# A change to a kernel

A Trainium2 kernel in raw Bass. Each change is traced through the code before it is run; then its result is given, and at the end why.

## The inputs

From the reference program:

~~~python
kernel_name = 'mk_gnn_resnorm_d2_gnn_r8_2baa54'
~~~

The reference program's inputs, by name, type and shape:

~~~text
x: float32 [12500, 128]
src: int32 [412500]
dst: int32 [412500]
edge_attr_4: float32 [412500, 4]
edge_attr_64: float32 [412500, 64]
node_vec1: float32 [12500, 1]
L0_gnn_W1: float32 [128, 128]
L0_gnn_b1: float32 [128]
L0_gnn_W2: float32 [128, 128]
L0_gnn_b2: float32 [128]
L1_gnn_W_sc0: float32 [32, 32]
L1_gnn_W_sc1: float32 [32, 32]
L1_gnn_W_l1_0: float32 [32, 32]
L1_gnn_W_l1_1: float32 [32, 32]
L1_gnn_W_fc1: float32 [64, 64]
L1_gnn_W_fc2: float32 [64, 128]
L1_gnn_W_l2_A0: float32 [32, 32]
L1_gnn_W_l2_B0: float32 [32, 32]
L1_gnn_W_l2_C1: float32 [32, 32]
L1_gnn_W_l2_D1: float32 [32, 32]
L1_gnn_W_l3_A: float32 [32, 1]
L1_gnn_W_l3_B: float32 [32, 1]
~~~

## The kernel

This version passes the check below. Parts that the changes do not touch are left out, as marked.

~~~python
from contextlib import ExitStack
import numpy as np
import concourse.bass as bass
from concourse import mybir
from concourse.alu_op_type import AluOpType as ALU
ACT = mybir.ActivationFunctionType
AX = mybir.AxisListType
F32 = mybir.dt.float32
BF16 = mybir.dt.bfloat16
I32 = mybir.dt.int32
I16 = mybir.dt.int16
F16 = mybir.dt.float16
U8 = mybir.dt.uint8
F32R = mybir.dt.float32r
P = 128
N = 12500
E = 412500
D = 128
MUL = 32
ES = 64
NB = -(-N // P)
# ... lines 22 to 24 left out
NG = -(-E // GE)
SLOTS = 8
FAR = 1 << 14
TC = -(-NG // P)
QB = 4
WIDE = P // 2
LAST = (NB + 1) * P - WIDE
NQ = (NB - 1) // QB
# ... lines 33 to 36 left out
HI = NB
# ... lines 38 to 47 left out
SG = 88
EDGE = SPARSE - SLOT
PAIRS = -(-(NB - FIRST) // 2)
THIN = -(-FIRST // 2)
STEPS_OF_N = 3
# ... lines 53 to 61 left out
BLK = 2 * P
assert JG * OWN == NB and WIDE == SLOT and E % STEP == 0 and P % BATCH == 0 and BATCH % UNIT == 0
PART = 10
SPAN = 2 * BLK
NSPAN = -(-PAIRS // 2)
HCH = 7
NHC = HI // HCH
XSLOTS = 2
# ... lines 70 to 72 left out
LEADING = -4096
PAIR = 2
# ... lines 75 to 140 left out
def later(g, n):
    return not isinstance(g, int) or g >= n
# ... lines 143 to 149 left out
        self.engine, self.table = engine, table
# ... lines 151 to 159 left out
class Constants:
    def __init__(self, nc, ctx, c, w):
        self.c, self.w, self.n_loads = c, w, 0
        def sb(name, shape, dt=F32):
            return ctx.enter_context(nc.sbuf_tensor(name, shape, dt))
# ... lines 165 to 183 left out
        self.cleared = sem("weights_cleared")
        self.made = sem("masks_made")
# ... lines 186 to 190 left out
    def load(self, sp):
# ... lines 192 to 207 left out
        for k in range(3):
            rows = slice(MUL * (k + 1), MUL * (k + 2))
# ... lines 210 to 220 left out
    def make_masks(self, dve):
# ... lines 222 to 229 left out
        dve.tensor_scalar(self.vec_hit[:], self.vec_i[:], 0.0, None, ALU.is_equal).then_inc(self.made, 1)
        dve.tensor_scalar(self.quad_ge[:], self.quad_i[:], 0.0, None, ALU.is_ge).then_inc(self.made, 1)
        dve.wait_ge(self.made, 4)
        dve.tensor_scalar(c.ident[:], c.iota[:], self.col[:, 0:1], None, ALU.is_equal)
        dve.tensor_reduce(self.vec_mask[:], self.vec_hit[:], AX.X, ALU.add).then_inc(self.made, 1)
        dve.scalar_tensor_tensor(self.quad_mask[:], self.quad_i[:], float(MUL), self.quad_ge[:],
                                 ALU.is_lt, ALU.mult).then_inc(self.made, 1)
    def scale_weights(self, dve):
        c = self.c
        dve.wait_ge(self.made, 6)
# ... lines 240 to 257 left out
class BoundsTable:
    def __init__(self, nc, ctx, c, dst_groups, bounds_dram, base_dram):
        self.nc = nc
        self.c, self.dst_groups, self.bounds_dram, self.base_dram = c, dst_groups, bounds_dram, base_dram
        def sb(name, shape, dt=F32):
            return ctx.enter_context(nc.sbuf_tensor(name, shape, dt))
        def sem(name):
            c.past_semaphores.append(ctx.enter_context(nc.semaphore(name)))
# ... lines 266 to 279 left out
    def store(self, sp):
        c = self.c
        sp.wait_ge(self.step, 6)
        with self.nc.allow_non_contiguous_dma(reason="a table of a few numbers per partition"):
            sp.dma_start(self.bounds_dram.rearrange("(c p) e -> p c e", p=P), self.bounds[:]).then_inc(self.moved, 16)
# ... lines 285 to 303 left out
def find_rows(nc, c, w, coarse, fine, dst_groups, node_vec, bounds_dram, base_dram, row_i, own):
    ctx = ExitStack()
    with ctx:
        def sem(n):
            c.past_semaphores.append(ctx.enter_context(nc.semaphore("w_" + n)))
# ... lines 309 to 313 left out
        def sb(n, shape, dt=F32):
            return ctx.enter_context(nc.sbuf_tensor("w_" + n, shape, dt))
# ... lines 316 to 332 left out
        landed, iotas, made, past_ready, past_used, quad_ready, rows_ready = [
            sem(n) for n in ("landed", "iotas", "made", "past_ready", "past_used", "quad_ready", "rows_ready")]
        vec_cleared, vec_landed, vec_ready = [sem(n) for n in ("vec_cleared", "vec_landed", "vec_ready")]
        with nc.Block() as block:
# ... lines 337 to 359 left out
            def _(dve):
# ... lines 361 to 367 left out
                dve.tensor_copy(marks_f[:], marks_i[:]).then_inc(made, 1)
                dve.wait_ge(made, 1)
# ... lines 370 to 376 left out
                dve.tensor_scalar(quad_f[:], quads[:, 0:JG], float(COARSE), None, ALU.mult).then_inc(made, 1)
# ... lines 378 to 380 left out
                for half in range(2):
                    js = slice(half * HALF, (half + 1) * HALF)
                    dve.wait_ge(near_landed[half], 16 * HALF)
                    dve.tensor_copy(near_f[:, js], near_i[:, js]).then_inc(made, 1)
                    dve.wait_ge(made, 3 + 3 * half)
# ... lines 386 to 390 left out
                    last.then_inc(made, 1)
                    dve.wait_ge(made, 4 + 3 * half)
                    dve.tensor_reduce(near[:, js], near_lt[:, js], AX.X, ALU.add).then_inc(made, 1)
                dve.wait_ge(made, 8)
                dve.tensor_tensor(row_i[:].rearrange("p (j k) -> p j k", k=OWN), near[:],
                                  quad_f[:, :, None].to_broadcast([P, JG, OWN]), ALU.add).then_inc(rows_ready, 1)
# ... lines 397 to 399 left out
            def _(pe):
# ... lines 401 to 406 left out
                pe.wait_ge(consts.made, 6)
                pe.wait_ge(vec_landed, 32)
                pe.transpose(vec_turned[:, 0:NB], vec_rows[:], c.ident[0:NB, 0:NB]).then_inc(vec_ready, 1)
def count_edges(nc, c, pairs_of_edges, first_edges, row_i, own, degree_dram, degree_rows, a_dram):
    ctx = ExitStack()
    with ctx:
        def sb(n, shape, dt=F32):
            return ctx.enter_context(nc.sbuf_tensor("a_" + n, shape, dt))
        def sem(n):
            c.past_semaphores.append(ctx.enter_context(nc.semaphore("a_" + n)))
# ... lines 417 to 457 left out
        iotas, tables, taken, chain, split, turned_ready, kept, hot_ready, unit_summed, unit_kept, unit_over = [
            sem(n) for n in ("iotas", "tables", "taken", "chain", "split", "turned_ready", "kept", "hot_ready",
                             "unit_summed", "unit_kept", "unit_over")]
        degree_ready, total_ready, all_ready, made, degree_stored = [
            sem(n) for n in ("degree_ready", "total_ready", "all_ready", "made", "degree_stored")]
# ... lines 463 to 477 left out
        with nc.Block() as block:
# ... lines 479 to 503 left out
            def _(sp):
                sp.dma_start(first_dst[:].rearrange("p g t -> p (g t)"), first_edges[:, SG * T:]
                             ).then_inc(first_landed, 16)
                sp.dma_start(c.first_src[:], first_edges[:, 0:SG * T]).then_inc(first_landed, 16)
# ... lines 508 to 515 left out
            def _(dve):
# ... lines 517 to 524 left out
                dve.tensor_scalar(shift[:], upper[:], float(HI), float(MISS), ALU.mult, ALU.add).then_inc(tables, 1)
# ... lines 526 to 573 left out
                def split_pair(m):
# ... lines 575 to 581 left out
                    dve.tensor_scalar(lo_i[:, b], of[:, :, :, 0], P - 1, None, ALU.bitwise_and).then_inc(chain, 1)
# ... lines 583 to 606 left out
                for m in range(PAIRS):
                    dve.wait_ge(kept, m + 1)
# ... lines 609 to 626 left out
                dve.tensor_scalar(all_right[:], turned[:, 0, 0:1], float(E), None, ALU.is_equal).then_inc(made, 1)
                dve.wait_ge(made, 1)
                dve.scalar_tensor_tensor(c.ok[:], turned[:, 0, 1:2], 0.0, all_right[:], ALU.is_equal, ALU.mult
                                         ).then_inc(made, 1)
                dve.wait_ge(made, 2)
                dve.tensor_scalar(c.ok_far[:], c.ok[:], float(4 * FAR), None, ALU.mult)
                dve.tensor_scalar(slow[:], c.ok[:], float(1 - NG), float(NG), ALU.mult, ALU.add).then_inc(made, 1)
                dve.wait_ge(made, 3)
                dve.tensor_copy(c.slow_groups[:], slow[0:1, :])
                dve.wait_ge(unit_over, ALL)
                dve.tensor_reduce(c.out_degree[:], over_d[:, 0:HI * UNIT].rearrange("p (h d) -> p h d", d=UNIT),
                                  AX.X, ALU.add).then_inc(made, 1)
                dve.wait_ge(src_summed, SG)
                dve.wait_ge(made, 4)
                dve.tensor_tensor(c.out_degree[:], c.out_degree[:], over_src, ALU.add)
            @block.tensor
            def _(pe):
                def turn(m):
                    pe.wait_ge(chain, (m + 1) * LINKS)
                    pe.wait_ge(split, m + 1)
                    if m >= 1:
                        pe.wait_ge(kept, m)
# ... lines 649 to 668 left out
                for u in range(ALL):
# ... lines 670 to 686 left out
                    if at == UNITS_OF // 2 and m == PAIRS - 1:
                        pe.wait_ge(total_ready, 2)
                        pe.wait_ge(kept, PAIRS)
# ... lines 690 to 694 left out
            def _(act):
                def keep(m):
# ... lines 697 to 700 left out
                    act.activation(key_pair[:, m % 3], turned[:, 1, 0:P, None].to_broadcast([P, P, 2]), ACT.Identity,
                                   bias=shift[:, 0:1]).then_inc(kept, 1)
# ... lines 703 to 717 left out
def norm_degrees(nc, c, edges, degree_rows):
    ctx = ExitStack()
    with ctx:
        def sb(n, shape, dt=F32):
            return ctx.enter_context(nc.sbuf_tensor("s_" + n, shape, dt))
        def sem(n):
            return ctx.enter_context(nc.semaphore("s_" + n))
# ... lines 725 to 745 left out
        with nc.Block() as block:
            @block.sync
            def _(sp):
                with groups(sp, "sp") as g:
                    sp.wait_ge(group_past, sp.snap(g + 1))
                    sp.dma_start(ends[:], edges[bass.ds(g, 1)].rearrange("a p e -> p (a e)")).then_inc(ends_landed, 16)
# ... lines 752 to 756 left out
            def _(dve):
# ... lines 758 to 762 left out
                with groups(dve, "dve") as g:
# ... lines 764 to 773 left out
                    dve.tensor_tensor(hi[:], hi[:], far[:, None, :].to_broadcast([P, 2, T]), ALU.add).then_inc(chain, 1)
# ... lines 775 to 782 left out
                    dve.tensor_tensor(degree[:], degree[:], counts[:, :, 0:HI], ALU.add).then_inc(group_past, 1)
# ... lines 784 to 786 left out
                dve.reciprocal(c.dout[:], root[:, 0])
                dve.reciprocal(c.din[:], root[:, 1]).then_inc(done, 1)
                dve.wait_ge(done, 3)
                dve.tensor_tensor(c.dinout[:], c.din[:], c.dout[:], ALU.mult)
            @block.tensor
            def _(pe):
                pe.transpose(turned[:, 0:NB], degree_rows[:], c.ident[0:NB, 0:NB]).then_inc(turned_ready, 1)
                with groups(pe, "pe") as g:
                    pe.wait_ge(hot_ready, pe.snap(g + 1))
                    for k in range(2):
                        for t in range(T):
                            mm = pe.matmul(counts[:, k, 0:HI], hot_lo[:, k, t, :], hot_hi[:, k, t, :], start=t == 0,
                                           stop=t == T - 1)
                    mm.then_inc(counts_ready, 1)
            @block.scalar
# ... lines 802 to 808 stand in the diff
            return ctx.enter_context(nc.sbuf_tensor(f"{name}_{n}", shape, dt))
        def sem(n):
            return ctx.enter_context(nc.semaphore(f"{name}_{n}"))
        early = sb("early", [P, (XSLOTS + 1) * HCH * D])
        x = early[:, 0:XSLOTS * HCH * D].rearrange("p (s h d) -> p s h d", s=XSLOTS, h=HCH)
# ... lines 814 to 820 stand in the diff
        few = ctx.enter_context(nc.psum_tensor(f"{name}_few", [P, 512], F32))
        ends = sb("ends", [P, 2 * T], I32)
        bounds = sb("bounds", [1, 2], I32)
        rel = sb("rel", [P, T])
        rest_rows = rows_of_group[:, SG % 2]
# ... lines 826 to 831 left out
        x_landed = [sem(f"x_landed{i}") for i in range(XSLOTS)]
        raw_landed = [sem(f"raw_landed{i}") for i in range(ASLOTS)]
        kept = [sem(f"x_kept{i}") for i in range(XSLOTS)] if scaled is not None else []
        cleared, ready, lead_ready, part0, part1, sums_kept = [
            sem(n) for n in ("cleared", "ready", "lead_ready", "part0", "part1", "sums_kept")]
        act_wide, dve_wide, act_used, dve_used = [sem(n) for n in ("act_wide", "dve_wide", "act_used", "dve_used")]
        flat = acc[:].rearrange("p b n -> p (b n)")
        by_own = flat[:, 0:NB * P].rearrange("p (j q k) -> p j k q", q=P, k=OWN)
        def rows(dram, i):
            full = HCH if i < NHC - 1 else HCH - 1
            r0 = i * HCH * P
            out = [(slice(0, P), slice(0, full), dram[r0:r0 + full * P, :].rearrange("(s p) d -> p s d", p=P))]
            if full < HCH:
                out.append((slice(0, TAIL), slice(full, HCH),
                            dram[N - TAIL:N, :].rearrange("(s p) d -> p s d", s=1)))
            return out
        def rows_of_slot(i):
            return sum(16 * len(rows(table, j)) for j in range(i % XSLOTS, i + 1, XSLOTS))
        def groups(engine, label):
            count = engine.alloc_register(f"{name}_{label}_groups")
            engine.load(count, c.slow_groups[0:1, 0:1])
            return engine.Fori(0, count)
# ... lines 854 to 863 stand in the diff
            slot = (2 * n + unit // 2) % USLOTS
            k = blocks_of(n // NHC)
            return (wide[unit % 2][:, slot, 0:h].rearrange("p h (b d) -> p b h d", b=2)[:, 0:k],
                    raw[:, n % ASLOTS, 0:k, h0:h0 + h, :])
# ... lines 868 to 876 stand in the diff
                    if q >= 2:
                        pool.wait_ge(few_ready, q - 1)
                    for t in range(T):
                        pool.indirect_dma_start(
                            out=rows_of_group[:, q % 2, t], out_offset=None, in_=table_of_rows,
                            in_offset=bass.IndirectOffsetOnAxis(ap=c.first_src[:, q * T + t:q * T + t + 1], axis=0),
                        ).then_inc(landed[q % 2], 16)
                landed_reg = pool.alloc_register(f"{name}_pool_landed")
                with groups(pool, "pool") as g:
                    due = worked_out(pool, landed_reg, g * 32 + 32)
                    pool.wait_ge(few_ready, SG - 1)
                    pool.wait_ge(ends_landed, due)
                    for t in range(T):
                        pool.indirect_dma_start(
                            out=rest_rows[:, t, :], out_offset=None, in_=table_of_rows,
                            in_offset=bass.IndirectOffsetOnAxis(ap=ends[:, t:t + 1], axis=0),
                        ).then_inc(rest_landed, 16)
            @block.sync
            def _(sp):
                def load_x(i):
# ... lines 897 to 904 stand in the diff
                        sp.dma_start(x[p, slot, s], of).then_inc(x_landed[slot], 16)
                def load_a(n):
                    span, i = divmod(n, NHC)
                    some, b, k = a_dram[2 * span // PART], 2 * span % PART, blocks_of(span)
# ... lines 909 to 911 left out
                    sp.dma_start(
                        raw[:, n % ASLOTS, 0:k].rearrange("p b h d -> p b (h d)"),
                        some[b:b + k, :, i * HCH * BLK:(i + 1) * HCH * BLK].rearrange("b p e -> p b e")
                    ).then_inc(raw_landed[n % ASLOTS], 16)
                if scaled is not None:
# ... lines 917 to 923 stand in the diff
                    for i in range(NHC - XSLOTS, NHC):
                        sp.wait_ge(kept[i % XSLOTS], rows_of_slot(i))
                with groups(sp, "sp") as g:
                    sp.wait_ge(group_past, sp.snap(g + 1))
                    sp.dma_start(ends[:], edges[bass.ds(g, 1)].rearrange("a p e -> p (a e)")).then_inc(ends_landed, 16)
                    sp.dma_start(bounds[:], bounds_dram[bass.ds(g, 1), :]).then_inc(ends_landed, 16)
            @block.scalar
# ... lines 931 to 940 stand in the diff
                def keep(s):
                    act.wait_ge(dve_used, 2 * (s + 1) * NHC)
                    first = FIRST + 4 * s
                    g, past = first, min(first + 2 * blocks_of(s), NB)
                    while g < past:
                        j, k = divmod(g, OWN)
                        some = min(past - g, OWN - k)
                        at = (g - first) * P
                        mul = act.activation(by_own[:, j, k:k + some],
                                             sums[s % 2][:, at:at + some * P].rearrange("p (k q) -> p k q", q=P),
                                             ACT.Copy, scale=c.ok[:, 0:1])
# ... lines 952 to 958 stand in the diff
                        unit = 2 * n + k
                        if unit >= USLOTS:
                            act.wait_ge(act_used, unit - (USLOTS - 1))
                        to, of = widen(n, 2 * k)
                        act.activation(to, of, ACT.Copy).then_inc(act_wide, 1)
                    if n >= NHC and n % NHC == 1:
                        keep(n // NHC - 1)
                keep(NSPAN - 1)
            @block.vector
            def _(dve):
                if scaled is not None:
                    for i in range(2):
                        dve.wait_ge(c.counts_stored[i], 16 * ((PAIRS - i + 1) // 2))
                dve.memset(flat[:, NB * P:(NB + 1) * P], 0.0)
                dve.memset(flat[:, 0:SPARSE], 0.0)
# ... lines 974 to 980 stand in the diff
                        dve.wait_ge(few_ready, q)
                    dve.tensor_tensor(hot, c.iota[:, None, 0:WIDE].to_broadcast([P, T, WIDE]),
                                      c.first_rel[:, q * T:(q + 1) * T, None].to_broadcast([P, T, WIDE]),
                                      ALU.is_equal).then_inc(hot_ready, 1)
                def add_few(q):
                    if q % T == 0:
                        dve.load(near, c.first_at[0:1, q:q + T])
                    there = bass.ds(dve.snap(near[q % T], min_val=0, max_val=EDGE), WIDE)
# ... lines 989 to 992 left out
                                             ALU.mult, ALU.add).then_inc(few_added, 1)
                def scale(i):
                    slot = i % XSLOTS
# ... lines 996 to 1014 stand in the diff
                    dve.tensor_scalar(lead, x[:, i % XSLOTS].bitcast(I32), LEADING, None, ALU.bitwise_and
                                      ).then_inc(lead_ready, 1)
                def take_rest(i):
# ... lines 1018 to 1026 stand in the diff
                        take_rest(n)
                    dve.wait_ge(raw_landed[n % ASLOTS], n // ASLOTS * 16 + 16)
                    for k in range(2):
                        unit = 2 * n + k
                        if unit >= USLOTS:
                            dve.wait_ge(dve_used, unit - (USLOTS - 1))
                        to, of = widen(n, 2 * k + 1)
                        dve.tensor_copy(to, of).then_inc(dve_wide, 1)
                    q = group_after(n)
                    if q is not None:
# ... lines 1037 to 1039 left out
                add_few(SG - 1)
# ... lines 1041 to 1045 left out
                with groups(dve, "dve") as g:
                    dve.wait_ge(ends_landed, dve.snap(g * 32 + 32))
                    dve.tensor_scalar(rel[:], ends[:, T:2 * T], c.base[:, bass.ds(g, 1)], c.ok_far[:, 0:1],
                                      ALU.subtract, ALU.add).then_inc(rel_ready, 1)
                    dve.reg_add(rels, rels, 1)
                    dve.load([first, past], bounds[0:1, :])
                    with dve.Fori(first, past, WIDE) as at:
                        dve.wait_ge(few_ready, SG)
# ... lines 1054 to 1062 left out
                        dve.wait_ge(sums_kept, NSPAN)
                        dve.wait_ge(few_added, SG)
# ... lines 1065 to 1070 left out
            def _(pe):
# ... lines 1072 to 1078 left out
                                       start=t == 0, stop=t == T - 1)
                    mm.then_inc(few_ready, 1)
                for s in range(NSPAN):
                    if s >= 2:
# ... lines 1083 to 1089 stand in the diff
                        for unit, k in enumerate(UNITS):
                            due = 2 * n + unit // 2
                            pe.wait_ge((act_wide, dve_wide)[unit % 2], due + 1)
                            for j in range(k):
                                for part in range(2):
                                    cols = blocks_of(s) * BLK
                                    mm = pe.matmul(sums[s % 2][:, 0:cols], parts[:, part, h],
                                                   wide[unit % 2][:, due % USLOTS, j, 0:cols],
                                                   start=h == 0 and part == 0, stop=h == HI - 1 and part == 1)
                                h += 1
                            mm.then_inc((act_used, dve_used)[unit % 2], 1)
                        if n >= 1 and group_after(n - 1) is not None:
# ... lines 1102 to 1106 left out
                with groups(pe, "pe") as g:
                    rows_due = pe.snap(g * (16 * T) + 16 * T)
                    bounds_due = worked_out(pe, bounds_reg, g * 32 + 32)
                    pe.wait_ge(few_ready, SG)
                    pe.wait_ge(ends_landed, bounds_due)
                    pe.load([first, past], bounds[0:1, :])
                    with pe.Fori(first, past, WIDE):
                        pe.wait_ge(rest_landed, rows_due)
                        pe.wait_ge(rest_hot_ready, visits)
                        for t in range(T):
                            mm = pe.matmul(rest_sums[:, 0:WIDE], rest_rows[:, t, :], hot[:, t, :], start=t == 0,
# ... lines 1118 to 1132 stand in the diff
            def _(pool):
                def body(i, b, blocks):
                    if later(i, 2):
                        pool.wait_ge(made, i - 1)
                    k = len(blocks)
                    pool.tensor_tensor(bias[:, b, 0:k], c.b1[:, None, :].to_broadcast([P, k, D]),
                                       c.dout[:, bass.ds(i * QB, k), None].to_broadcast([P, k, D]),
                                       ALU.mult).then_inc(bias_ready, 1)
                node_steps(pool, body)
            @block.scalar
            def _(act):
                def body(i, b, blocks):
                    if later(i, 2):
# ... lines 1146 to 1152 stand in the diff
                    pe.wait_ge(agg_ready, i + 1)
                    if later(i, 2):
                        pe.wait_ge(made, i - 1)
                    for j, n in enumerate(blocks):
                        mm = pe.matmul(prod[b][0:n, j, :], agg[:, b, j, 0:n], c.w1[:], start=True, stop=True)
                    mm.then_inc(prod_ready, 1)
                node_steps(pe, body)
            @block.vector
            def _(dve):
# ... lines 1162 to 1167 stand in the diff
                        last = dve.scalar_tensor_tensor(out[0:n, b, j], prod[b][0:n, j, :],
# ... lines 1169 to 1174 stand in the diff
                def body(i, b, blocks):
                    sp.wait_ge(made, i + 1)
                    for p, s, rows in rows_of(table, i, blocks):
                        sp.dma_start(rows, out[p, b, s]).then_inc(stored[b], 16)
# ... lines 1179 to 1181 left out
def stores_of(b):
    steps = (NQ - b + 1) // 2
    return steps + (NB - NQ * QB if NQ % 2 == b else 0)
class Norm:
    def __init__(self, nc, ctx, name):
        sb = lambda n, shape: ctx.enter_context(nc.sbuf_tensor(name + n, shape, F32))
        self.stats = sb("stats", [P, QB, 6])
        self.mean_var = sb("mean_var", [P, 2, QB, 2])
        self.root = sb("root", [P, 2, QB])
        self.rstd = sb("rstd", [P, 2, QB])
        self.shift = sb("shift", [P, 2, QB])
# ... lines 1193 to 1226 left out
    def apply_scaled(self, act, y, out, i, b, blocks):
        act.wait_ge(self.shift_ready, i + 1)
        for j, n in enumerate(blocks):
            last = act.activation(out[0:n, j], y[0:n, j], ACT.Identity, bias=self.shift[0:n, b, j:j + 1],
                                  scale=self.rstd[0:n, b, j:j + 1])
# ... lines 1232 to 1238 left out
def second_nodes(nc, c, x, acc, x1_dram, table):
    ctx = ExitStack()
    with ctx:
        def sb(n, shape):
            return ctx.enter_context(nc.sbuf_tensor("n2_" + n, shape, F32))
        def sem(n):
            return ctx.enter_context(nc.semaphore("n2_" + n))
# ... lines 1246 to 1256 left out
        agg_ready, prod_ready, xb_ready, y_ready, x1_ready, turned_ready, x1t_ready, both_ready, feat_ready, tail = [
            sem(n) for n in ("agg_ready", "prod_ready", "xb_ready", "y_ready", "x1_ready", "turned_ready",
# ... lines 1259 to 1263 left out
        with nc.Block() as block:
            @block.sync
            def _(sp):
                def load(i, slot, blocks):
                    if later(i, AHEAD):
                        sp.wait_ge(xb_ready, i - (AHEAD - 1))
                    for p, sl, rows in rows_of(x, i, blocks):
                        sp.dma_start(xin[p, slot, sl], rows).then_inc(tail if blocks[-1] < P else landed[slot], 16)
                def store_x1(i, slot, blocks):
                    b = slot % 2
                    sp.wait_ge(x1_ready, i + 1)
                    for p, sl, rows in rows_of(x1_dram, i, blocks):
                        sp.dma_start(rows, x1[p, b, sl]).then_inc(x1_stored[b], 16)
                def store_features(i, slot, blocks):
                    b = slot % 2
                    sp.wait_ge(feat_ready, i + 1)
                    for p, sl, rows in rows_of(table, i, blocks):
                        sp.dma_start(rows, feat[p, b, sl]).then_inc(feat_stored[b], 16)
# ... lines 1282 to 1286 left out
            def _(act):
                act.wait_ge(s.set_up, 1)
                def stage_sums(i, b, blocks):
                    if later(i, 2):
                        act.wait_ge(prod_ready, i - 1)
                    act.activation(agg[:, b, 0:len(blocks)], acc[:, bass.ds(i * QB, len(blocks)), :], ACT.Copy
                                   ).then_inc(agg_ready, 1)
# ... lines 1294 to 1299 left out
                def scale_features(i, b, blocks):
# ... lines 1301 to 1303 left out
                    for j, n in enumerate(blocks):
                        last = act.activation(feat[0:n, b, j], both[b][0:n, j, :], ACT.Copy,
                                              scale=c.node_vec[0:n, bass.ds(i * QB + j, 1)])
# ... lines 1307 to 1310 left out
            def _(pe):
                def convolve(i, b, blocks):
                    pe.wait_ge(agg_ready, i + 1)
# ... lines 1314 to 1317 left out
                    mm.then_inc(prod_ready, 1)
# ... lines 1319 to 1354 left out
            def _(dve):
                dve.memset(turned[:], 0.0)
                s.clear(dve)
                def residual(i, b, blocks):
                    dve.wait_ge(xb_ready, i + 1)
                    dve.wait_ge(prod_ready, i + 1)
# ... lines 1361 to 1377 left out
def product_edges(nc, c, table, edges, attr, scalars, acc, x1_dram, out_dram, bounds_dram):
    ctx = ExitStack()
    with ctx:
        def sb(n, shape, dt=F32):
            return ctx.enter_context(nc.sbuf_tensor("t_" + n, shape, dt))
        def ps(n, shape=(P, 512)):
            return ctx.enter_context(nc.psum_tensor("t_" + n, list(shape), F32))
        def sem(n):
            return ctx.enter_context(nc.semaphore("t_" + n))
# ... lines 1387 to 1390 left out
        rows = sb("rows", [P, SLOTS, T, D])
# ... lines 1392 to 1429 left out
        groups_past, cleared, rel_ready, hot_ready, sums_ready, sums_added = [
            sem(n) for n in ("groups_past", "cleared", "rel_ready", "hot_ready", "sums_ready", "sums_added")]
# ... lines 1432 to 1434 left out
        nodes_landed, agg_ready, bank_ready, conv_ready, args_ready, trig_ready, y_ready, var_ready, root_ready, shift_ready = [
            sem(n) for n in ("nodes_landed", "agg_ready", "bank_ready", "conv_ready", "args_ready", "trig_ready", "y_ready",
# ... lines 1437 to 1462 left out
        with nc.Block() as block:
            @block.sync
            def _(sp):
# ... lines 1466 to 1468 left out
                def load_nodes(i, n, blocks):
                    if later(n, 1):
                        sp.wait_ge(mixed, n * MIXED)
                    parts = node_rows(x1_dram, i, blocks)
                    for p, sl, rows_ in parts:
                        sp.dma_start(x1[p, sl], rows_).then_inc(nodes_landed, 16 * PAIR // len(parts))
# ... lines 1475 to 1495 left out
                nth = last_steps(sp, "sp", load_nodes)
# ... lines 1497 to 1517 left out
            def _(act):
                def hide(g):
# ... lines 1520 to 1522 left out
                    act.activation(hidden[:], layer1[:], ACT.Silu, scale=0.125).then_inc(hidden_ready, 1)
# ... lines 1524 to 1544 left out
                def keep_skip(i, n, blocks):
# ... lines 1546 to 1548 left out
                    for j, k in enumerate(blocks):
                        last = act.activation(skip[0:k, j], turned[0:k, j], ACT.Copy,
                                              scale=c.node_vec[0:k, bass.ds(i * PAIR + j, 1)])
# ... lines 1552 to 1558 left out
                def normalise(i, n, blocks):
# ... lines 1560 to 1562 left out
                    for j, k in enumerate(blocks):
                        last = act.activation(out[0:k, j], y[0:k, j], ACT.Identity, bias=shift[0:k, j:j + 1],
                                              scale=rstd[0:k, j:j + 1])
                    last.then_inc(out_ready, 1)
                    act.wait_ge(out_ready, n + 1)
                    parts = node_rows(out_dram, i, blocks)
                    for p, sl, rows_ in parts:
                        act.dma_start(rows_, out[p, sl]).then_inc(out_stored, 32 // len(parts))
# ... lines 1571 to 1599 left out
            def _(pe):
# ... lines 1601 to 1622 left out
                def convolve(i, n, blocks):
                    pe.wait_ge(agg_ready, n + 1)
# ... lines 1625 to 1689 left out
            def _(dve):
# ... lines 1691 to 1695 left out
                dve.memset(y[:], 0.0).then_inc(cleared, 1)
                dve.wait_ge(cleared, 1)
                dve.tensor_copy(columns, c.iota[:, 0:WIDE]).then_inc(cleared, 1)
# ... lines 1699 to 1707 left out
                dve.wait_ge(cleared, 2)
# ... lines 1709 to 1764 left out
                def take_sums(i, n):
                    if later(n, 1):
                        dve.wait_ge(bank_ready, n)
                    dve.tensor_copy(agg[:], acc[:, :, bass.ds(i * PAIR, PAIR), :]).then_inc(agg_ready, 1)
# ... lines 1769 to 1784 left out
                def mix_nodes(i, n, blocks):
                    due = worked_out(dve, nodes_reg, n + 1)
                    dve.wait_ge(cleared, 2)
# ... lines 1788 to 1807 left out
                    dve.wait_ge(cleared, 2)
# ... lines 1809 to 1823 left out
                def body(g, slot, r, i):
# ... lines 1825 to 1828 left out
                    dve.tensor_scalar(rel[:], ends[:, slot, T:2 * T], c.base[:, bass.ds(g, 1)], None,
                                      ALU.subtract).then_inc(rel_ready, 1)
                    dve.reg_add(rels, rels, 1)
                    with dve.Fori(first, past, WIDE) as at:
                        to = dve.snap(side, min_val=0, max_val=1)
# ... lines 1834 to 1858 left out
                dve.wait_ge(cleared, 2)
                dve.wait_ge(sums_added, visits)
                last_steps(dve, "dve", step)
def gnn_kernel(nc, x, edges, first_edges, pairs_of_edges, coarse, fine, dst_groups, attr, scalars, node_vec, w, out):
    def dram(name, shape, dt=F32):
        return nc.dram_tensor(name, shape, dt, kind="Internal").ap()
    bounds_dram = dram("bounds_dram", [TC * P, 2], I32)
    base_dram = dram("base_dram", [TC * P])
    degree_dram = dram("degree_dram", [NB * P])
    table_0, table_1, table_2 = (dram(f"table_{i}", [N, D]) for i in range(3))
    x1_dram = dram("x1_dram", [N, D])
    a_dram = [dram(f"a_dram_{i}", [PART, P, HI * BLK], U8) for i in range(-(-PAIRS // PART))]
    class Kept:
        pass
    ctx = ExitStack()
    with ctx:
        def sb(name, shape, dt=F32):
            return ctx.enter_context(nc.sbuf_tensor(name, shape, dt))
        c = Kept()
        c.past_semaphores = []
        c.near_landed = [ctx.enter_context(nc.semaphore(f"near_landed{j}")) for j in range(2)]
        c.staged_landed = [ctx.enter_context(nc.semaphore(f"staged_landed{j}")) for j in range(4)]
        c.counts_stored = [ctx.enter_context(nc.semaphore(f"counts_stored{j}")) for j in range(2)]
# ... lines 1882 to 1892 left out
        c.dout, c.din, c.dinout = sb("c_dout", [P, NB]), sb("c_din", [P, NB]), sb("c_dinout", [P, NB])
        c.ok, c.ok_far, c.out_degree = sb("c_ok", [P, 1]), sb("c_ok_far", [P, 1]), sb("c_out_degree", [P, HI])
        c.slow_groups = sb("c_slow_groups", [1, 1], I32)
        c.first_step = sb("c_first_step", [1, 1], I32)
        with nc.sbuf_tensor("c_first_src", [P, SG * T], I32) as c.first_src, \
                nc.sbuf_tensor("c_first_rel", [P, SG * T], BF16) as c.first_rel, \
                nc.sbuf_tensor("c_first_at", [1, SG], I32) as c.first_at:
            with nc.sbuf_tensor("row_i", [P, NB], I32) as row_i, nc.sbuf_tensor("own", [P, NB + 1], F32) as own, \
                    nc.sbuf_tensor("degree_rows", [NB, P], F32) as degree_rows:
# ... lines 1902 to 1911 stand in the diff
                          bounds_dram)
WEIGHTS = ["L0_gnn_W1", "L0_gnn_b1", "L0_gnn_W2", "L0_gnn_b2", "L1_gnn_W_sc0", "L1_gnn_W_sc1", "L1_gnn_W_l1_0",
           "L1_gnn_W_l1_1", "L1_gnn_W_fc1", "L1_gnn_W_fc2", "L1_gnn_W_l2_A0", "L1_gnn_W_l2_B0", "L1_gnn_W_l2_C1",
           "L1_gnn_W_l2_D1", "L1_gnn_W_l3_A", "L1_gnn_W_l3_B"]
def kernel(**inputs):
# ... lines 1917 to 1924 left out
    edges = np.concatenate([src_groups, dst_groups.reshape(NG, P, T)], axis=2)
    first_edges = edges[:SG].reshape(SG, P, 2, T).transpose(1, 2, 0, 3).reshape(P, 2 * SG * T)
# ... lines 1927 to 1957 left out
~~~

## The check

Each version is built for the chip and then run in the instruction-level simulator with its race detector on. The run must end, and the outputs must be finite and agree with the reference within bounds. A version can fail by a data race, a semaphore race, a deadlock, NaN or inf, wrong values, a read of memory that it has not written, or a refusal by the build. The simulator fills memory that was never written with NaN and refuses most reads of bytes that still belong to an earlier tile.

## Change 1, to the kernel above

~~~diff
--- before.py
+++ after.py
@@ -802,7 +802,7 @@
             def _(act):
                 act.wait_ge(done, 2)
                 act.activation(root[:], least[:], ACT.Sqrt).then_inc(root_ready, 1)
-def convolve_counts(nc, c, name, table, a_dram, edges, bounds_dram, acc, scaled=None):
+def convolve_counts(nc, c, name, table, a_dram, edges, bounds_dram, acc, parts, scaled=None):
     ctx = ExitStack()
     with ctx:
         def sb(n, shape, dt=F32):
@@ -814,7 +814,6 @@
         lead = early[:, XSLOTS * HCH * D:].rearrange("p (h d) -> p h d", h=HCH).bitcast(I32)
         rows_of_group = early[:, 0:2 * T * D].rearrange("p (s t d) -> p s t d", s=2, t=T)
         hot = early[:, 2 * T * D:2 * T * D + T * WIDE].rearrange("p (t w) -> p t w", t=T)
-        parts = sb("parts", [P, 2, HI, D], F32R)
         raw = sb("raw", [P, ASLOTS, 2, HCH, BLK], U8)
         wide = [sb(f"wide_{n}", [P, USLOTS, 2, SPAN], F32R) for n in ("act", "dve")]
         sums = [ctx.enter_context(nc.psum_tensor(f"{name}_sums{i}", [P, SPAN], F32)) for i in range(2)]
@@ -854,10 +853,11 @@
         def blocks_of(span):
             return min(2, PAIRS - 2 * span)
         def group_after(n):
-            q, rest = divmod(n - NHC - 1, STEPS_OF_N)
+            q, rest = divmod(n - first_group, STEPS_OF_N)
             return q if rest == 0 and 0 <= q < SG else None
         table_of_rows = table if scaled is None else scaled
-        assert NHC + 2 + (SG - 1) * STEPS_OF_N < NSPAN * NHC
+        first_group = 1 if scaled is None else NHC + 1
+        assert first_group + 1 + (SG - 1) * STEPS_OF_N < NSPAN * NHC
         def widen(n, unit):
             h0 = sum(UNITS[:unit])
             h = UNITS[unit]
@@ -868,9 +868,9 @@
         with nc.Block() as block:
             @block.gpsimd
             def _(pool):
-                pool.wait_ge(part1, NHC)
-                pool.wait_ge(part0, NHC)
                 if scaled is not None:
+                    pool.wait_ge(part1, NHC)
+                    pool.wait_ge(part0, NHC)
                     for i in range(NHC - XSLOTS, NHC):
                         pool.wait_ge(kept[i % XSLOTS], rows_of_slot(i))
                 for q in range(SG):
@@ -897,8 +897,7 @@
                     slot = i % XSLOTS
                     if i >= XSLOTS:
                         sp.wait_ge(part1, i - (XSLOTS - 1))
-                        if scaled is not None:
-                            sp.wait_ge(kept[slot], rows_of_slot(i - XSLOTS))
+                        sp.wait_ge(kept[slot], rows_of_slot(i - XSLOTS))
                     if i == NHC - 1:
                         sp.wait_ge(cleared, 1)
                     for p, s, of in rows(table, i):
@@ -917,7 +916,7 @@
                     for i in range(2):
                         sp.wait_ge(c.counts_stored[i], 16 * ((PAIRS - i + 1) // 2))
                 for n in range(NSPAN * NHC):
-                    if n < NHC:
+                    if scaled is not None and n < NHC:
                         load_x(n)
                     load_a(n)
                 if scaled is not None:
@@ -931,10 +930,9 @@
             def _(act):
                 def take_lead(i):
                     slot = i % XSLOTS
-                    if scaled is not None:
-                        act.wait_ge(ready, i + 1)
-                        for p, s, to in rows(scaled, i):
-                            act.dma_start(to, x[p, slot, s]).then_inc(kept[slot], 16)
+                    act.wait_ge(ready, i + 1)
+                    for p, s, to in rows(scaled, i):
+                        act.dma_start(to, x[p, slot, s]).then_inc(kept[slot], 16)
                     act.wait_ge(lead_ready, i + 1)
                     act.activation(parts[:, 0, i * HCH:(i + 1) * HCH], lead.bitcast(F32), ACT.Copy
                                    ).then_inc(part0, 1)
@@ -952,7 +950,7 @@
                         g += some
                     mul.then_inc(sums_kept, 1)
                 for n in range(NSPAN * NHC):
-                    if n < NHC:
+                    if scaled is not None and n < NHC:
                         take_lead(n)
                     act.wait_ge(raw_landed[n % ASLOTS], n // ASLOTS * 16 + 16)
                     for k in range(2):
@@ -974,7 +972,7 @@
                 dve.sem_inc(group_past, 1)
                 near = [dve.alloc_register(f"{name}_near{i}") for i in range(T)]
                 def make_few_hot(q):
-                    if q == 0:
+                    if q == 0 and scaled is not None:
                         dve.wait_ge(part0, NHC)
                         dve.wait_ge(part1, NHC)
                     if q >= 1:
@@ -996,19 +994,16 @@
                     if i == NHC - 1:
                         if i >= XSLOTS:
                             dve.wait_ge(part1, i - (XSLOTS - 1))
-                            if scaled is not None:
-                                dve.wait_ge(kept[slot], rows_of_slot(i - XSLOTS))
+                            dve.wait_ge(kept[slot], rows_of_slot(i - XSLOTS))
                         dve.memset(x[:, slot, HCH - 1, :], 0.0).then_inc(cleared, 1)
                     dve.wait_ge(x_landed[slot], rows_of_slot(i))
-                    if scaled is not None:
-                        dve.tensor_tensor(x[:, slot], x[:, slot],
-                                          c.dout[:, i * HCH:(i + 1) * HCH, None].to_broadcast([P, HCH, D]), ALU.mult
-                                          ).then_inc(ready, 1)
+                    dve.tensor_tensor(x[:, slot], x[:, slot],
+                                      c.dout[:, i * HCH:(i + 1) * HCH, None].to_broadcast([P, HCH, D]), ALU.mult
+                                      ).then_inc(ready, 1)
                 def take_lead(i):
                     if i == NHC - 1:
                         dve.wait_ge(cleared, 1)
-                    if scaled is not None:
-                        dve.wait_ge(ready, i + 1)
+                    dve.wait_ge(ready, i + 1)
                     if i >= 1:
                         dve.wait_ge(part0, i)
                         dve.wait_ge(part1, i)
@@ -1018,9 +1013,10 @@
                     dve.wait_ge(lead_ready, i + 1)
                     dve.tensor_tensor(parts[:, 1, i * HCH:(i + 1) * HCH], x[:, i % XSLOTS], lead.bitcast(F32),
                                       ALU.subtract).then_inc(part1, 1)
-                scale(0)
+                if scaled is not None:
+                    scale(0)
                 for n in range(NSPAN * NHC):
-                    if n < NHC:
+                    if scaled is not None and n < NHC:
                         take_lead(n)
                         if n + 1 < NHC:
                             scale(n + 1)
@@ -1083,7 +1079,7 @@
                         pe.wait_ge(sums_kept, s - 1)
                     for i in range(NHC):
                         n = s * NHC + i
-                        if s == 0:
+                        if s == 0 and scaled is not None:
                             pe.wait_ge(part0, i + 1)
                             pe.wait_ge(part1, i + 1)
                         h = i * HCH
@@ -1118,15 +1114,17 @@
                                            stop=t == T - 1)
                         mm.then_inc(rest_ready, 1)
                         pe.reg_add(visits, visits, 1)
-def first_nodes(nc, c, acc, table):
+def first_nodes(nc, c, acc, table, parts):
     ctx = ExitStack()
     with ctx:
         agg = ctx.enter_context(nc.sbuf_tensor("n1_agg", [P, 2, QB, P], F32))
         bias = ctx.enter_context(nc.sbuf_tensor("n1_bias", [P, 2, QB, D], F32))
         out = ctx.enter_context(nc.sbuf_tensor("n1_out", [P, 2, QB, D], F32))
+        lead = ctx.enter_context(nc.sbuf_tensor("n1_lead", [P, 2, QB, D], I32))
         prod = [ctx.enter_context(nc.psum_tensor(f"n1_prod{b}", [P, QB, D], F32)) for b in range(2)]
-        agg_ready, prod_ready, bias_ready, made = [
-            ctx.enter_context(nc.semaphore("n1_" + n)) for n in ("agg_ready", "prod_ready", "bias_ready", "made")]
+        agg_ready, prod_ready, bias_ready, made, cleared, lead_ready, part0, part1 = [
+            ctx.enter_context(nc.semaphore("n1_" + n)) for n in ("agg_ready", "prod_ready", "bias_ready", "made",
+                                                                 "cleared", "lead_ready", "part0", "part1")]
         stored = [ctx.enter_context(nc.semaphore(f"n1_stored{i}")) for i in range(2)]
         with nc.Block() as block:
             @block.gpsimd
@@ -1146,7 +1144,14 @@
                         act.wait_ge(prod_ready, i - 1)
                     act.activation(agg[:, b, 0:len(blocks)], acc[:, bass.ds(i * QB, len(blocks)), :],
                                    ACT.Copy).then_inc(agg_ready, 1)
+                    if later(i, 1):
+                        take_lead(i - 1, (b + 1) % 2, QB)
+                def take_lead(i, b, k):
+                    act.wait_ge(lead_ready, i + 1)
+                    act.activation(parts[:, 0, bass.ds(i * QB, k), :], lead[:, b, 0:k].bitcast(F32), ACT.Copy
+                                   ).then_inc(part0, 1)
                 node_steps(act, body)
+                take_lead(NQ, NQ % 2, NB - NQ * QB)
             @block.tensor
             def _(pe):
                 def body(i, b, blocks):
@@ -1162,6 +1167,10 @@
                 def body(i, b, blocks):
                     if later(i, 2):
                         dve.wait_ge(stored[b], (i - b) * 8)
+                    if blocks[-1] < P:
+                        dve.wait_ge(part1, i - 1)
+                        dve.memset(out[:, b, len(blocks) - 1], 0.0).then_inc(cleared, 1)
+                        dve.wait_ge(cleared, 1)
                     dve.wait_ge(bias_ready, i + 1)
                     dve.wait_ge(prod_ready, i + 1)
                     for j, n in enumerate(blocks):
@@ -1169,6 +1178,16 @@
                                                         c.dinout[0:n, bass.ds(i * QB + j, 1)], bias[0:n, b, j],
                                                         ALU.mult, ALU.add)
                     last.then_inc(made, 1)
+                    k = len(blocks)
+                    if later(i, 2):
+                        dve.wait_ge(part0, i - 1)
+                        dve.wait_ge(part1, i - 1)
+                    dve.wait_ge(made, i + 1)
+                    dve.tensor_scalar(lead[:, b, 0:k], out[:, b, 0:k].bitcast(I32), LEADING, None, ALU.bitwise_and
+                                      ).then_inc(lead_ready, 1)
+                    dve.wait_ge(lead_ready, i + 1)
+                    dve.tensor_tensor(parts[:, 1, bass.ds(i * QB, k), :], out[:, b, 0:k], lead[:, b, 0:k].bitcast(F32),
+                                      ALU.subtract).then_inc(part1, 1)
                 node_steps(dve, body)
             @block.sync
             def _(sp):
@@ -1902,10 +1921,12 @@
                 find_rows(nc, c, w, coarse, fine, dst_groups, node_vec, bounds_dram, base_dram, row_i, own)
                 count_edges(nc, c, pairs_of_edges, first_edges, row_i, own, degree_dram, degree_rows, a_dram)
                 norm_degrees(nc, c, edges, degree_rows)
-            with nc.sbuf_tensor("acc_0", [D, NB + 1, P], F32) as acc:
-                convolve_counts(nc, c, "c1", x, a_dram, edges, bounds_dram, acc, table_0)
-                first_nodes(nc, c, acc, table_1)
-                convolve_counts(nc, c, "c2", table_1, a_dram, edges, bounds_dram, acc)
+            with nc.sbuf_tensor("acc_0", [D, NB + 1, P], F32) as acc, \
+                    nc.sbuf_tensor("parts", [P, 2, HI, D], F32R) as parts:
+                convolve_counts(nc, c, "c1", x, a_dram, edges, bounds_dram, acc, parts, table_0)
+                first_nodes(nc, c, acc, table_1, parts)
+                convolve_counts(nc, c, "c2", table_1, a_dram, edges, bounds_dram, acc, parts)
+            with nc.sbuf_tensor("acc_1", [D, NB + 1, P], F32) as acc:
                 second_nodes(nc, c, x, acc, x1_dram, table_2)
         with nc.sbuf_tensor("acc_2", [D, 2, NB + 1, P], F32) as acc:
             product_edges(nc, c, table_2, edges, attr, scalars, acc, x1_dram, out,
~~~

### Trace

1. The hunks, in order.
 - `convolve_counts` takes `parts` as an argument, and its own `parts` F32R [P, 2, HI, D] goes.
 - `first_group` is 1 for c2 and NHC+1 for c1; the assert follows it.
 - In c2 the gpsimd waits on `part0`/`part1`, `load_x`, both `take_lead`s, `scale`, and the DVE and PE waits on `part0`/`part1` go. In c1 they stay, with the inner `scaled` tests folded away.
 - `first_nodes` gains `lead` I32 [P, 2, QB, D], semaphores `cleared`, `lead_ready`, `part0`, `part1`, an ACT `take_lead`, a DVE tail memset, a mask and a subtract into `parts`.
 - In `gnn_kernel`, `acc_0` and `parts` enclose c1, `first_nodes` and c2. `second_nodes` then runs in a new `with` that opens `acc_1`, [D, NB + 1, P] F32.

2. Constants. NB = ceil(12500/128) = 98 = HI, HCH = 7, NHC = 14. NQ = 97//4 = 24, so step 24 has blocks 96 and 97, and block 97 has 12500 - 12416 = 84 rows. `parts` is 2*98*128*4 = 100352 bytes per partition and `acc_0` is 99*128*4 = 50688. In c1 and c2 both were live before as well, so their total does not grow. `first_nodes` holds 151040 bytes of these plus four buffers of 4096 (agg, bias, out, lead), 167424 in all before the `c_` tensors. Those also fit beside c1's larger buffers, so no overflow shows.

3. c1. Every removed `if scaled is not None` stood around code that c1 executed already. `first_group` = 15 gives the same groups as `n - NHC - 1`. The old assert's NHC + 2 equals 15 + 1. c1 is unchanged.

4. `first_nodes`, trips by hand.
 - i=0: ACT writes agg[0] and takes no lead. DVE makes out[0], waits `made` ≥ 1, masks into lead[0], waits `lead_ready` ≥ 1, and subtracts into parts[:, 1, 0:4].
 - i=1: ACT writes agg[1], then `take_lead(0, 0, 4)` waits `lead_ready` ≥ 1.
 - i=2: DVE rewrites lead[0] after `part0` ≥ 1 and `part1` ≥ 1, which are the two readers of step 0.
 - i=10: ACT takes lead 9, slot 1, blocks 36 to 39. DVE waits `part0` ≥ 9 and `part1` ≥ 9, meaning steps 0 to 8, the last users of lead[0].
 - i=24: ACT takes step 23, then `take_lead(24, 0, 2)` outside the loop covers blocks 96 and 97. Totals are 25 on `part0` and 25 on `part1`.

5. Is there a cycle between ACT and DVE? ACT in step i waits for `lead_ready` ≥ i, so for DVE step i-1. That step needs `prod_ready` ≥ i, which needs `agg_ready` ≥ i, already signalled by ACT in step i-1, and `part0` ≥ i-2, signalled in ACT's step i-2. PE needs `made` ≥ i-2 there. Nothing looks forward, so no cycle.

6. Is `out[b]` overwritten while a reader is live? The store is guarded by `dve.wait_ge(stored[b], (i - b) * 8)`: at i=24, 192 = 12 stores of 16. The subtract of step i-2 reads it on DVE itself. Step i-1 has since waited for `made` and `lead_ready` increments of later DVE instructions, and the Trainium skill says that DVE is strict FIFO and that a held-off next operation starts after the pipe empties. Before the tail memset there is also `part1` ≥ 23, which covers step 22. The memset of out[:, 0, 1] clears all 128 partitions, `cleared` ≥ 1 is waited, and the product then fills rows 0 to 83. Rows 84 to 127 enter `parts` as zeros, as `x` did formerly.

7. Operands. The mask reads `out` as I32 in SBUF and writes I32. The subtract reads two F32 SBUF views that start at partition 0 and writes F32R. ACT copies F32 into F32R. These are the kinds of instruction that `convolve_counts` used, with matching shapes [P, k, D]. Block i*QB+j at partition n is the same node that `rows(table, i)` placed at `parts[n, :, h]`, so c2's matmul gets the same operand.

8. c2 without its split. `parts` is fully written before `first_nodes` ends: blocks 0 to 95 by steps 0 to 23, 96 and 97 by step 24. The matmuls sit in the next `nc.Block`. `rows_of_group` and `hot` overlay `x` and `lead` inside `early`, but c2 no longer calls `load_x`, `scale` or `take_lead`, so the dropped waits guard nothing there. `kept` is empty in c2 and is not indexed.

9. The earlier few groups in c2. With `first_group` = 1, group 0 is made at n=1 and PE reaches it at n=2. Could `add_few(0)` read `flat[:, 0:SPARSE]` before its memset lands? The sum comes from a PE matmul that needs `hot_ready`, incremented by a DVE instruction behind the memset in the FIFO, and `few_ready` leads back to DVE. `bass.ds(..., max_val=EDGE)` bounds it to the sparse part, while `keep` starts at FIRST. That question closes on the printed lines; the body at 989 to 992 is left out.

10. The scope of the accumulator. c2 writes its sums into `acc`, which is then `acc_0`: through `flat` by memset, `add_few` and the `groups` loop, and through `by_own` in `keep`. The `with` that holds `acc_0` and `parts` ends after c2. The next line is `with nc.sbuf_tensor("acc_1", [D, NB + 1, P], F32) as acc:` and its only statement is `second_nodes(nc, c, x, acc, x1_dram, table_2)`. Who writes `acc_1`? No copy or convolution stands between the allocation and the call.

11. Could `second_nodes` fill it first? Its ACT does `act.activation(agg[:, b, 0:len(blocks)], acc[:, bass.ds(i * QB, len(blocks)), :], ACT.Copy)`. For i=0 `later(0, 2)` is false, so this read of blocks 0 to 3 comes straight after `s.set_up`. The convolution that made these sums ran under `acc_0`. The read expects its data at the same address: both allocations start at the same nesting level with the same 50688 bytes, so the address very likely coincides and the bytes physically hold c2's result. But those bytes were written as `acc_0`, released since, and are read as `acc_1`. The check refuses most reads of bytes that still belong to an earlier tile. If the address did not coincide, the read would find bytes of `parts` or unwritten memory, which is no better.

12. Weighing. Steps 3 to 9 close: the new split in `first_nodes` is ordered and c2 gets the right `parts`. Step 11 is met on every schedule, at the first `stage_sums` of `second_nodes`, after c1, `first_nodes` and c2 have run. The forecast is a refused read of another tensor's bytes. The remaining doubt is whether the coinciding address of the reopened buffer is let through.

Verdict before the run: it reads memory that it has not written, or goes out of bounds (chance of passing: 14 in 100).

### Result

The version read memory that it had not written, or went out of bounds.

~~~text
RuntimeError: Attempt to read data for sbuf tensor acc_1 (id: 135) accessed memory that's potentially conflicting with
  - acc_0 (line 1924, 
~~~

## Trying a fix

Steps 10 and 11 of the trace found it: the refused reader is `acc_1` (id 135), and `acc_0`, placed at line 1924 where the message is cut, still owns the sums. `second_nodes` has to run inside `acc_0`'s scope, with only `parts` released before it.

~~~diff
--- before.py
+++ after.py
@@ -1922,10 +1922,9 @@
                 count_edges(nc, c, pairs_of_edges, first_edges, row_i, own, degree_dram, degree_rows, a_dram)
                 norm_degrees(nc, c, edges, degree_rows)
-            with nc.sbuf_tensor("acc_0", [D, NB + 1, P], F32) as acc, \
-                    nc.sbuf_tensor("parts", [P, 2, HI, D], F32R) as parts:
-                convolve_counts(nc, c, "c1", x, a_dram, edges, bounds_dram, acc, parts, table_0)
-                first_nodes(nc, c, acc, table_1, parts)
-                convolve_counts(nc, c, "c2", table_1, a_dram, edges, bounds_dram, acc, parts)
-            with nc.sbuf_tensor("acc_1", [D, NB + 1, P], F32) as acc:
+            with nc.sbuf_tensor("acc_0", [D, NB + 1, P], F32) as acc:
+                with nc.sbuf_tensor("parts", [P, 2, HI, D], F32R) as parts:
+                    convolve_counts(nc, c, "c1", x, a_dram, edges, bounds_dram, acc, parts, table_0)
+                    first_nodes(nc, c, acc, table_1, parts)
+                    convolve_counts(nc, c, "c2", table_1, a_dram, edges, bounds_dram, acc, parts)
                 second_nodes(nc, c, x, acc, x1_dram, table_2)
         with nc.sbuf_tensor("acc_2", [D, 2, NB + 1, P], F32) as acc:
~~~

`second_nodes` now reads the tensor that c2 wrote, as before the change. `parts` opens after `acc_0` and closes first, so its 100352 bytes are free again and `second_nodes` needs no more space than formerly. No wait or count moves. The remaining risk is a hidden fault in `second_nodes` onwards, or in the new split, whose values only the final comparison checks; the trace's reasoning makes that unlikely. Chance of passing: 87 in 100.

The patched version passed the check.

The run confirms that the scope was the fault the check met; the patched version was not run on a chip. With the patch `second_nodes` reads the tensor that c2 wrote, and `parts` closes before the call. It adds no wait and gives up only the separate name `acc_1`; `parts` still stays live through c1, `first_nodes` and c2. The printed lines show no second place to mend.

## Why change 1 failed

The deciding rule is the check's own: most reads of bytes that still belong to an earlier tile are refused, and a newly opened tensor does not take over what was written under another name. Before the change the `with` of `acc_0` enclosed `second_nodes` as well as both convolutions, so writer and reader shared one allocation.

Both accumulators take 50688 bytes per partition and open at the same nesting level. The same allocations are open when each of them opens, so their addresses very likely coincide, though none is printed. A chip would then read the right sums with or without the patch, and the patch only quiets the check (not run). With an offset, a chip would read wrong bytes without the patch, and the patch would cure that.

The trace in hindsight. The forecast was right, and steps 10 and 11 decided it. Recounting gives 50688, 100352 and 167424 bytes, 84 tail rows, 25 increments each on `part0` and `part1`, and 192 on `stored`; all stand. The comparison with c1's buffers in step 2 holds whatever `ASLOTS` and `USLOTS` are: with one slot each, `early`, `wide` and `raw` take 22528 bytes per partition, against 16384 for the four buffers of `first_nodes`. Step 9 rested in part on the left-out body of `add_few`. The first result settles the doubt in step 12, whether the reopened buffer is let through: it is not. It also shows that the two tensors overlap, though not that they start at one address. The pass of the patched version, with the same `first_nodes` and c2, agrees with steps 2 to 9 in the simulator.

To carry over. When a change splits or moves the `with` that allocates an SBUF tensor, list every later reader of its data and check that it still reads the same allocation, or one into which the data has been written; a new tensor of the same shape at the same place does not inherit the contents in this check.
